# A change to a kernel

A Trainium2 kernel in Tile for eight cores. Each change is traced through the code before it is run; then its result is given, and at the end why.

## The inputs

From the reference program:

~~~python
kernel_name = 'mk_xattn_seq_d2_seqx_r4_04096b'
~~~

The reference program's inputs, by name, type and shape, before any split over the cores:

~~~text
x: bfloat16 [32, 112, 320]
ctx_2048: bfloat16 [32, 375, 512]
fside_S_0: bfloat16 [112]
L0_xattn_Wq: bfloat16 [320, 320]
L0_xattn_Wk: bfloat16 [320, 512]
L0_xattn_Wv: bfloat16 [320, 512]
L0_xattn_Wk_ip: bfloat16 [320, 512]
L0_xattn_Wv_ip: bfloat16 [320, 512]
L0_xattn_Wo: bfloat16 [320, 320]
L0_xattn_bo: bfloat16 [320]
L1_xattn_W_q: bfloat16 [320, 320]
L1_xattn_W_k: bfloat16 [512, 320]
L1_xattn_W_v: bfloat16 [512, 320]
L1_xattn_W_k_ip: bfloat16 [512, 320]
L1_xattn_W_v_ip: bfloat16 [512, 320]
L1_xattn_W_out: bfloat16 [320, 320]
L1_xattn_b_out: bfloat16 [320]
~~~

## The kernel

This version passes the check below.

~~~python
import ml_dtypes
import numpy as np
from concourse import mybir
import concourse.bass as bass
F32 = mybir.dt.float32
BF = mybir.dt.bfloat16
AF = mybir.ActivationFunctionType
ALU = mybir.AluOpType
AX = mybir.AxisListType
SH = ("core_a", "core_b", "hbm")
NB, S, C, T, E, H = 4, 112, 320, 375, 512, 20
TXT0, TXT1 = 77, 371
KP = 400
OFF = (0, 128, 192)
ROWS0 = (128, 128, 119)
ROWS1 = (128, 128, 115)
LIM0 = (4.0 * 60.0) ** 2
LIM1 = (4.0 * 37.0) ** 2
C1 = 6.0
def input_shard_spec():
    return {"x": (SH, None, None), "ctx_2048": (SH, None, None)}
def _tables():
    p = np.arange(128)
    k = p % 32
    ident = np.eye(128)
    bones = (p[:, None] // 16 == p[None, :] // 16)
    b4 = ((k >= 16) & (k < 20)) * 1.0
    def strip(cols):
        t = np.zeros((128, 72))
        for c, v in cols.items():
            t[:, c] = v
        return t
    mt = (p < 77) * 1.0
    ss = [strip({31: mt, 32: 1 - mt}), strip({32: 1.0}), strip({31: 1.0, 39: 1.0}), strip({31: 1.0}), strip({31: b4})]
    c = np.arange(32)
    def sel(f):
        return np.concatenate([f(k[:, None], c[None, :], g) for g in range(5)], 1) * 1.0
    s0 = sel(lambda r, c, g: r == 2 * g + c // 16)
    s1 = sel(lambda r, c, g: ((r == g) & (c < 16)) | ((r == 8 + g) & (c >= 16) & (c < 20)))
    s4 = sel(lambda r, c, g: (r == g) & (c >= 16) & (c < 20))
    tb = np.concatenate([bones, ident] + ss + [s0, s1, s4], 1).astype(np.float32).astype(ml_dtypes.bfloat16)
    mA = (p // 16 % 2 == 0) * 1.0
    fl = np.where((k >= 8) & (k < 13), 1e-24, 1.0)
    tf = np.stack([mA, 1 - mA, mt, 1 - mt, 0.25 * b4, 0.5 * b4, fl], 1)
    return np.ascontiguousarray(tb), np.ascontiguousarray(tf.astype(np.float32))
def kernel(tc, ins, outs):
    nc = tc.nc
    out = outs[0]
    tb_np, tf_np = _tables()
    tb_d = nc.inline_tensor(tb_np)
    tf_d = nc.inline_tensor(tf_np)
    cx = ins["ctx_2048"][:, :, :].rearrange("b t c -> (b t) c")
    xf = ins["x"][:, :, :].rearrange("b t c -> (b t) c")
    pools = []
    def pool(name, bufs=1, psum=False):
        cm = tc.psum_pool(name=name, bufs=bufs) if psum else tc.sbuf_pool(name=name, bufs=bufs)
        pools.append(cm)
        return cm.__enter__()
    shr = pool("shr", 1)
    fix = pool("fix", 1)
    cst = pool("cst")
    wk = pool("wk", 2)
    vp = pool("vp", 2)
    pp = pool("pp", 16)
    kp0 = pool("kp0", 2)
    prp = pool("prp", 6)
    psc = pool("psc", 2, True)
    pacc = pool("pacc", 1, True)
    pgen = pool("pgen", 2, True)
    def ct(shape, dt, name):
        return cst.tile(shape, dt, name=name)
    tb = ct([128, tb_np.shape[1]], BF, "tb")
    tf = ct([128, tf_np.shape[1]], F32, "tf")
    bones, ident = tb[:, 0:128], tb[:, 128:256]
    def strip(i, first):
        o = 256 + 72 * i + 31 - first
        return tb[:, o:o + 32]
    def selm(i, g):
        o = 256 + 360 + 160 * i + 32 * g
        return tb[:, o:o + 32]
    def pair_tile(name):
        return shr.tile([128, 2, 4, C], BF, name=name, tag=name)
    def wT(t, src):
        nc.sync.dma_start_transpose(t, src[:, :])
        return t
    def sqT(name, src, rows):
        t = ct([128, 3, rows], BF, name)
        nc.sync.dma_start_transpose(t[:, 0:2, :], src[:, 0:256])
        nc.sync.dma_start_transpose(t[:, 2:3, :], src[:, 192:320])
        return t
    ctxT = ct([128, 4, 1536], BF, "ctxT")
    ctxE = ct([128, 4, 16], BF, "ctxE")
    nc.gpsimd.memset(ctxT[:, :, 1500:1536], 0.0)
    def ctx_piece(a, b):
        nc.sync.dma_start_transpose(ctxT[:, :, a:b], cx[a:b, :])
    def wload(t, src):
        nc.sync.dma_start(out=t, in_=src[:, :].rearrange("(k p) c -> p k c", p=128))
        return t
    e0, e1, e2, e3 = [pair_tile(f"e{i}") for i in range(4)]
    WkT = wT(e0[:, 0], ins["L0_xattn_Wk"])
    ctx_piece(0, 384)
    WkiT = wT(e0[:, 1], ins["L0_xattn_Wk_ip"])
    nc.scalar.dma_start(out=tb[:], in_=tb_d[:, :])
    nc.scalar.dma_start(out=tf[:], in_=tf_d[:, :])
    xT = sqT("xT", xf, 448)
    WqT = sqT("WqT", ins["L0_xattn_Wq"], C)
    WviT = wT(e1[:, 0], ins["L0_xattn_Wv_ip"])
    WvT = wT(e1[:, 1], ins["L0_xattn_Wv"])
    ctx_piece(384, 768)
    wo_n = ct([128, 3, C], BF, "wo_n")
    Wo = ins["L0_xattn_Wo"]
    nc.sync.dma_start(out=wo_n[:, 0:2, :], in_=Wo[0:256, :].rearrange("(k p) c -> p k c", p=128))
    nc.sync.dma_start(out=wo_n[0:64, 2, :], in_=Wo[256:320, :])
    bo = ct([128, 3], BF, "bo")
    for i in range(3):
        nc.scalar.dma_start(out=bo[:, i:i + 1], in_=ins["L0_xattn_bo"][OFF[i]:OFF[i] + 128].unsqueeze(1))
    ctx_piece(768, 1136)
    ctx_piece(1136, 1488)
    nc.sync.dma_start_transpose(ctxE[:], cx[1484:1500, :])
    nc.vector.tensor_copy(ctxT[:, :, 1488:1500], ctxE[:, :, 4:16])
    Wki1 = wload(e2[:, 0], ins["L1_xattn_W_k_ip"])
    Wk1 = wload(e2[:, 1], ins["L1_xattn_W_k"])
    Wv1 = wload(e3[:, 0], ins["L1_xattn_W_v"])
    Wvi1 = wload(e3[:, 1], ins["L1_xattn_W_v_ip"])
    Wq1 = ct([128, 3, C], BF, "Wq1")
    nc.sync.dma_start(out=Wq1[:, 0:2, :], in_=ins["L1_xattn_W_q"][0:256, :].rearrange("(k p) c -> p k c", p=128))
    nc.sync.dma_start(out=Wq1[:, 2, :], in_=ins["L1_xattn_W_q"][192:320, :])
    Wout = ct([128, 5, C], BF, "Wout")
    nc.gpsimd.memset(Wout[:], 0.0)
    for j in range(4):
        nc.sync.dma_start(
            out=Wout[32 * j:32 * j + 16, :, :],
            in_=ins["L1_xattn_W_out"][:, :].rearrange("(g j d) c -> j d g c", j=4, d=16)[j])
    bout = ct([1, C], BF, "bout")
    nc.sync.dma_start(out=bout[:], in_=ins["L1_xattn_b_out"][:].unsqueeze(0))
    mbc = ct([128, S], BF, "mbc")
    nc.sync.dma_start(out=mbc[:], in_=ins["fside_S_0"][:].unsqueeze(0).broadcast_to([128, S]))
    KT1 = ct([128, 3, NB, KP], BF, "KT1")
    nc.gpsimd.memset(KT1[:, :, :, T:KP], 0.0)
    V1 = ct([128, NB, 3, H, 32], BF, "V1")
    nc.gpsimd.memset(V1[:, :, :, :, 20:32], 0.0)
    U = ct([128, NB, 3, T + 1], BF, "U")
    xTb = ct([128, 3, 448], BF, "xTb")
    x1T = ct([128, 3, 448], BF, "x1T")
    WoT = ct([128, 5, C], BF, "WoT")
    q2 = [ct([128, 3, NB, 2, S], BF, f"q2_{l}") for l in range(2)]
    thr = [ct([128, NB, 3], F32, f"thr{l}") for l in range(2)]
    qmx = [ct([128, NB, 3], F32, f"qmx{l}") for l in range(2)]
    res = ct([S, NB, C], BF, "res")
    def gen():
        return pgen.tile([128, 512], F32, name="gen")
    cnt = [0]
    def evac(o, i, eng=None):
        if eng is None:
            cnt[0] += 1
            eng = "a" if cnt[0] % 2 else "v"
        if eng == "a":
            nc.scalar.activation(o, i, AF.Copy)
        else:
            nc.vector.tensor_copy(o, i)
    def kproj(dst, W, b, t0, t1, mc):
        g = gen()
        n = t1 - t0
        for kc in range(4):
            nc.tensor.matmul(g[:, 0:n], W[:, kc, OFF[mc]:OFF[mc] + 128], ctxT[:, kc, b * T + t0:b * T + t1],
                             start=kc == 0, stop=kc == 3)
        nc.vector.tensor_copy(dst[:, mc, t0:t1], g[:, 0:n])
    def kproj0(dst, b, mc):
        g = gen()
        for t0, t1, W in ((0, TXT0, WkT), (TXT0, T, WkiT)):
            for kc in range(4):
                nc.tensor.matmul(g[:, t0:t1], W[:, kc, OFF[mc]:OFF[mc] + 128], ctxT[:, kc, b * T + t0:b * T + t1],
                                 start=kc == 0, stop=kc == 3)
        nc.vector.tensor_copy(dst[:, mc, 0:T], g[:, 0:T])
    def vproj(W, b, tk):
        g = gen()
        for kc in range(4):
            a = b * T + tk * 128
            nc.tensor.matmul(g[:, 0:C], ctxT[:, kc, a:a + 128], W[:, kc, :], start=kc == 0, stop=kc == 3)
        return g[:, 0:C].rearrange("p (h d) -> p h d", h=H)
    def limits(l, b, K):
        m = wk.tile([128, 3], F32, name="mabs")
        nc.vector.tensor_reduce(m[:], K[:, :, 0:T], AX.X, ALU.max, apply_absolute_value=True)
        m2 = wk.tile([128, 4], BF, name="m2")
        nc.vector.tensor_tensor(m2[:, 0:3], m[:], m[:], ALU.mult)
        g = gen()
        nc.tensor.matmul(g[:, 0:3], bones, m2[:, 0:3], start=True, stop=True)
        r = thr[l][:, b, :]
        nc.vector.tensor_scalar(r, g[:, 0:3], (1.0 / LIM0, 1.0 / LIM1)[l], 1e-20, ALU.mult, ALU.add)
        nc.vector.reciprocal(r, r)
        return r
    def qproj(l, b, W, src, lim):
        g = gen()
        for mc in range(3):
            for kc in range(3):
                lo = 64 if kc == 2 else 0
                nc.tensor.matmul(g[:, mc * S:(mc + 1) * S], W[lo:128, kc, OFF[mc]:OFF[mc] + 128],
                                 src[lo:128, kc, b * S:(b + 1) * S], start=kc == 0, stop=kc == 2)
        gq = g[:, 0:3 * S]
        sq = wk.tile([128, 3 * S], BF, name="sq")
        nc.scalar.activation(sq[:], gq, AF.Square)
        qs = wk.tile([128, 3, 2, S], BF, name="qs")
        for e in range(2):
            nc.scalar.activation(qs[:, :, e, :], gq.rearrange("p (m s) -> p m s", m=3), AF.Copy, scale=tf[:, e:e + 1])
        qn = gen()
        nc.tensor.matmul(qn[:, 0:3 * S], bones, sq[:], start=True, stop=True)
        qv = qn[:, 0:3 * S].rearrange("p (m s) -> p m s", m=3)
        gt = wk.tile([128, 3, S], BF, name="gt")
        nc.vector.tensor_tensor(gt[:], qv, lim.unsqueeze(2).broadcast_to([128, 3, S]), ALU.is_le)
        nc.vector.tensor_tensor(q2[l][:, :, b], qs[:], gt[:].unsqueeze(2).broadcast_to([128, 3, 2, S]), ALU.mult)
        nc.vector.tensor_reduce(qmx[l][:, b, :], qv, AX.X, ALU.max)
    G_MC = (0, 0, 1, 1, 2)
    G_R = (0, 2, 0, 2, 2)
    GO = (0, 2, 1, 3, 4)
    class Scores:
        def __init__(self, l):
            self.l = l
        def pair(self, b, blks, K):
            ps = psc.tile([128, 2, 512], F32, name="ps")
            p = pp.tile([128, 2, 2, 224], BF, name="p")
            n = len(blks)
            for s, (g, tk) in enumerate(blks):
                mc, r0 = G_MC[g], G_R[g]
                for r in range(2):
                    lo = 32 * (r0 + r)
                    nc.tensor.matmul(ps[:, r, s * 224:(s + 1) * 224],
                                     K[lo:lo + 32, mc, tk * 128:(tk + 1) * 128],
                                     q2[self.l][lo:lo + 32, mc, b, :, :], start=True, stop=True)
            src = ps[:, :, 0:224 * n].rearrange("p r (s q) -> p s r q", s=n)
            if self.l:
                nc.scalar.activation(p[:, 0:n], src, AF.Exp, scale=0.25, bias=mC1[:])
            else:
                nc.scalar.activation(p[:, 0:n], src, AF.Exp, scale=0.25)
            return [(k, (p, s)) for s, k in enumerate(blks)]
    mC1 = ct([128, 1], F32, "mC1")
    nc.gpsimd.memset(mC1[:], -C1)
    def pv(acc, c0, blocks, rows, stat, first=None, **kw):
        for tk in range(3):
            p, s = blocks[tk]
            n = rows[tk]
            for j in range(4):
                st = tk == 0 if first is None else (first and tk == 0)
                nc.tensor.matmul(acc[32 * j:32 * j + 32, c0:c0 + S], stat(tk, j)[0:n],
                                 p[0:n, s, j // 2, (j % 2) * S:(j % 2 + 1) * S], start=st, stop=tk == 2,
                                 tile_position=(0, 32 * j), skip_group_check=first is not None)
    def spread(i, F, g, o):
        for j in range(4):
            nc.tensor.matmul(o[32 * j:32 * j + 32], selm(i, g)[32 * j:32 * j + 32], F[32 * j:32 * j + 32, :],
                             start=True, stop=True, tile_position=(32 * j, 32 * j))
    def spread_mul(i, F, dst, other, dt=None):
        for g0, g1 in ((0, 4), (4, 5)):
            n = (g1 - g0) * S
            gx = gen()
            for g in range(g0, g1):
                spread(i, F, g, gx[:, (g - g0) * S:(g - g0 + 1) * S])
            nc.vector.tensor_tensor(dst[:, g0:g1, :], gx[:, 0:n].rearrange("p (g s) -> p g s", s=S), other[:, g0:g1, :], ALU.mult)
    GB = {0: 0, 2: 1, 1: 2, 3: 3}
    wo_e = shr.tile([128, 3, H, 2, 16], BF, name="wo_e", tag="big")
    nc.gpsimd.memset(wo_n[64:128, 2, :], 0.0)
    for cc in range(3):
        nc.gpsimd.tensor_copy(wo_e[:, cc], wo_n[:, cc].rearrange("p (h d) -> p h d", h=H).unsqueeze(2).broadcast_to([128, H, 2, 16]))
    for i in range(3):
        nc.gpsimd.tensor_scalar(xTb[:, i, :], xT[:, i, :], bo[:, i:i + 1], None, ALU.add)
    SEQ = [(0, 0), (0, 1), (0, 2), (2, 0), (2, 1), (2, 2), (1, 0), (1, 1), (1, 2), (3, 0), (3, 1), (3, 2),
           (4, 0), (4, 1), (4, 2)]
    class L0:
        def __init__(self, b):
            self.b = b
        def proj(self):
            b = self.b
            def k(mc):
                if mc == 0:
                    self.K = kp0.tile([128, 3, KP], BF, name="KT0")
                    nc.gpsimd.memset(self.K[:, :, T:KP], 0.0)
                kproj0(self.K, b, mc)
            def q():
                qproj(0, b, WqT, xT, limits(0, b, self.K))
            def v(i):
                if i == 0:
                    self.V = vp.tile([128, 3, H, 32], BF, name="V0")
                    nc.gpsimd.memset(self.V[:, 1:3, :, 0:16], 0.0)
                    nc.vector.tensor_scalar(self.V[:, 0, :, 0:16], vproj(WvT, b, 0), tf[:, 2:3], None, ALU.mult)
                elif i == 1:
                    nc.vector.tensor_scalar(self.V[:, 0, :, 16:32], vproj(WviT, b, 0), tf[:, 3:4], None, ALU.mult)
                else:
                    nc.vector.tensor_copy(self.V[:, i - 1, :, 16:32], vproj(WviT, b, i - 1))
            return [lambda i=i: k(i) for i in range(3)] + [q] + [lambda i=i: v(i) for i in range(4)]
        def steps(self):
            b = self.b
            d = {}
            def s(i):
                d.update(sc0.pair(b, SEQ[2 * i:2 * i + 2], self.K))
            def v(i):
                if i == 0:
                    self.A = pacc.tile([128, 512], F32, name="accA")
                    self.B = pacc.tile([128, 512], F32, name="accB")
                    self.pvs = wk.tile([128, 5, S], BF, name="pvs")
                g = GO[i]
                blk = [d[g, tk] for tk in range(3)]
                pv(self.B, S, blk, ROWS0, lambda tk, j: strip(0 if tk == 0 else 1, 2 * i), first=i == 0)
                if i == 4:
                    pv(self.B, 0, blk, ROWS0, lambda tk, j: self.V[:, tk, 4 * g + j, :], first=False)
                else:
                    pv(self.A, i * S, blk, ROWS0, lambda tk, j: self.V[:, tk, 4 * g + j, :])
            def e1():
                self.F = wk.tile([128, S], BF, name="F")
                zc = wk.tile([128, S], F32, name="zc")
                nc.vector.tensor_scalar(zc[:], self.B[:, S:2 * S], 1e-30, None, ALU.max)
                nc.scalar.activation(self.pvs[:, 0:4, :], self.A[:, 0:4 * S].rearrange("p (g s) -> p g s", s=S), AF.Copy)
                nc.scalar.activation(self.pvs[:, 4, :], self.B[:, 0:S], AF.Copy)
                nc.vector.reciprocal(zc[:], zc[:])
                nc.vector.tensor_copy(self.F[:], zc[:])
            def e2():
                self.o0 = wk.tile([128, 5, S], BF, name="o0")
                spread_mul(0, self.F, self.o0, self.pvs)
            def e3():
                gx = gen()
                for cc in range(3):
                    for i in range(5):
                        nc.tensor.matmul(gx[:, cc * S:(cc + 1) * S], WoT[:, GO[i], OFF[cc]:OFF[cc] + 128], self.o0[:, i, :],
                                         start=i == 0, stop=i == 4)
                nc.vector.tensor_tensor(x1T[:, :, b * S:(b + 1) * S], gx[:, 0:3 * S].rearrange("p (c s) -> p c s", c=3),
                                        xTb[:, :, b * S:(b + 1) * S], ALU.add)
            sl = [lambda i=i: s(i) for i in range(8)]
            vl = [lambda i=i: v(i) for i in range(5)]
            return sl, vl, [e1, e2, e3]
    def wo_prep():
        for g in range(5):
            t = pgen.tile([128, 1024], BF, name="gen")
            for cc in range(3):
                n = 64 if cc == 2 else 128
                nc.tensor.transpose(t[:, cc * 128:cc * 128 + n], wo_e[0:n, cc, 4 * g:4 * g + 4].rearrange("p h u d -> p (h u d)"),
                                    ident[0:n, 0:n])
            evac(WoT[:, g, :], t[:, 0:C])
    ctxS = ct([128, 4, NB, 4, 32], BF, "ctxS")
    Vip = ct([128, NB, C + 16], BF, "Vip")
    rn = ct([128, NB], F32, "rn")
    def ip_prep():
        nc.gpsimd.memset(ctxS[:], 0.0)
        sqS = shr.tile([128, 4, NB, 4, 32], BF, name="sqS", tag="big")
        nc.gpsimd.memset(sqS[:], 0.0)
        nc.gpsimd.memset(Vip[:, :, C:C + 16], 0.0)
        for kc in range(4):
            src = ctxT[:, kc, 0:1500].rearrange("p (b t) -> p b t", b=NB)[:, :, TXT1:T].unsqueeze(2).broadcast_to([128, NB, 4, 4])
            nc.gpsimd.tensor_copy(ctxS[:, kc, :, :, 16:20], src)
            nc.gpsimd.tensor_tensor(sqS[:, kc, :, :, 16:20], ctxS[:, kc, :, :, 16:20], ctxS[:, kc, :, :, 16:20], ALU.mult)
        gn = gen()
        for b in range(NB):
            for kc in range(4):
                nc.tensor.matmul(gn[:, b:b + 1], sqS[:, kc, b].rearrange("p j c -> p (j c)"), strip(3, 0)[:, 0:1],
                                 start=kc == 0, stop=kc == 3)
        nm = wk.tile([128, NB], F32, name="nm")
        nc.vector.tensor_scalar(nm[:], gn[:, 0:NB], 1e-24, None, ALU.max)
        nc.scalar.activation(nm[:], nm[:], AF.Sqrt)
        nc.vector.reciprocal(nm[:], nm[:])
        nc.vector.tensor_scalar(rn[:], nm[:], tf[:, 5:6], None, ALU.mult)
        for b in range(NB):
            g = gen()
            for kc in range(4):
                nc.tensor.matmul(g[:, 0:C], ctxS[:, kc, b].rearrange("p j c -> p (j c)"), Wvi1[:, kc, :], start=kc == 0, stop=kc == 3)
            evac(Vip[:, b, 0:C], g[:, 0:C])
    def l1_proj(b):
        def k(mc):
            kproj(KT1[:, :, b], Wk1, b, 0, TXT1, mc)
        def v(tk):
            nc.vector.tensor_copy(V1[:, b, tk, :, 0:16], vproj(Wv1, b, tk))
        def gram(k):
            g = gen()
            a = b * T + k * 128
            n = T - k * 128
            for kc in range(4):
                nc.tensor.matmul(g[:, 0:n], ctxT[:, kc, a:a + 128], ctxT[:, kc, a:a + n], start=kc == 0, stop=kc == 3)
            m = min(128, n)
            nc.vector.tensor_copy(U[:, b, k, k * 128:k * 128 + m], g[:, 0:m])
            if n > 128:
                nc.vector.tensor_scalar(U[:, b, k, (k + 1) * 128:T], g[:, 128:n], 2.0, None, ALU.mult)
            nc.gpsimd.tensor_scalar(V1[:, b, k, :, 16:20], U[:, b, k, TXT1:T].unsqueeze(1).broadcast_to([128, H, 4]),
                                    1.0 if k == 2 else 0.5, 1.0, ALU.mult, ALU.mult)
        return [lambda i=i: k(i) for i in range(3)] + [lambda i=i: v(i) for i in range(3)] + [lambda i=i: gram(i) for i in range(3)]
    def kip_proj():
        for mc in range(3):
            g = gen()
            for kc in range(4):
                nc.tensor.matmul(g[:, 0:16], Wki1[:, kc, OFF[mc]:OFF[mc] + 128],
                                 ctxT[:, kc, 0:1500].rearrange("p (b t) -> p b t", b=NB)[:, :, TXT1:T], start=kc == 0, stop=kc == 3)
            nc.vector.tensor_copy(KT1[:, mc, :, TXT1:T], g[:, 0:16].rearrange("p (b t) -> p b t", b=NB))
    class L1:
        def __init__(self, b):
            self.b = b
        def q(self):
            qproj(1, self.b, Wq1, x1T, limits(1, self.b, KT1[:, :, self.b]))
        def steps(self):
            b = self.b
            d = {}
            st = self
            def s(i):
                d.update(sc1.pair(b, SEQ[2 * i:2 * i + 2], KT1[:, :, b]))
            def v(i):
                if i == 0:
                    st.A = pacc.tile([128, 512], F32, name="accA")
                    st.B = pacc.tile([128, 512], F32, name="accB")
                    st.pvs = wk.tile([128, 5, S], BF, name="pvs")
                g = GO[i]
                blk = [d[g, tk] for tk in range(3)]
                pv(st.B, S, blk, ROWS1, lambda tk, j: strip(2, i), first=i == 0)
                if i == 4:
                    pv(st.B, 0, blk, ROWS1, lambda tk, j: V1[:, b, tk, 4 * g + j, :], first=False)
                else:
                    pv(st.A, i * S, blk, ROWS1, lambda tk, j: V1[:, b, tk, 4 * g + j, :])
            pr = {}
            def u(i, m):
                g = GO[i]
                n = ROWS1[m]
                up = gen()
                for k in range(m + 1):
                    p, sl = d[g, k]
                    kn = ROWS1[k]
                    nc.tensor.matmul(up[0:n, 0:448], U[0:kn, b, k, m * 128:m * 128 + n],
                                     p[0:kn, sl].rearrange("p r q -> p (r q)"), start=k == 0, stop=k == m)
                p, sl = d[g, m]
                t = prp.tile([128, 1, 2, 224], BF, name="pr")
                nc.vector.tensor_tensor(t[0:n, 0], up[0:n, 0:448].rearrange("p (r q) -> p r q", r=2), p[0:n, sl], ALU.mult)
                pr[i, m] = (t, 0)
            def n(i):
                pv(st.B, 2 * S, [pr[i, m] for m in range(3)], ROWS1, lambda tk, j: strip(3, 8 + i), first=False)
            def e1():
                zc = wk.tile([128, S], F32, name="zc")
                n2 = wk.tile([128, S], F32, name="n2")
                nc.vector.tensor_scalar(zc[:], st.B[:, S:2 * S], 1e-30, None, ALU.max)
                nc.scalar.activation(st.pvs[:, 0:4, :], st.A[:, 0:4 * S].rearrange("p (g s) -> p g s", s=S), AF.Copy)
                nc.scalar.activation(st.pvs[:, 4, :], st.B[:, 0:S], AF.Copy)
                nc.vector.reciprocal(zc[:], zc[:])
                nc.vector.tensor_tensor(n2[:], st.B[:, 2 * S:3 * S], zc[:], ALU.mult)
                nc.vector.tensor_tensor(n2[:], n2[:], zc[:], ALU.mult)
                nc.vector.tensor_scalar(n2[:], n2[:], tf[:, 6:7], None, ALU.max)
                nc.scalar.activation(n2[:], n2[:], AF.Sqrt)
                nc.vector.reciprocal(n2[:], n2[:])
                st.F = wk.tile([128, S], BF, name="F")
                nc.vector.tensor_tensor(st.F[:], n2[:], zc[:], ALU.mult)
            def e2():
                st.ob = wk.tile([128, 5, S], BF, name="ob")
                spread_mul(1, st.F, st.ob, st.pvs)
                st.sr = wk.tile([128, 5, S], BF, name="sr")
                nc.gpsimd.tensor_scalar(st.sr[:], st.ob[:], rn[:, b:b + 1], 1.0, ALU.mult, ALU.mult)
            def e3():
                fu = wk.tile([128, 5, S], BF, name="fu")
                for i0, i1 in ((0, 2), (2, 5)):
                    gx = gen()
                    for i in range(i0, i1):
                        mc, r0 = G_MC[GO[i]], G_R[GO[i]]
                        for j in range(4):
                            lo = 32 * (r0 + j // 2)
                            nc.tensor.matmul(gx[32 * j:32 * j + 32, (i - i0) * S:(i - i0 + 1) * S], KT1[lo:lo + 32, mc, b, TXT1 - 16:TXT1 + 16],
                                             q2[1][lo:lo + 32, mc, b, j % 2, :], start=True, stop=True, tile_position=(lo, 32 * j))
                    n = (i1 - i0) * S
                    nc.vector.scalar_tensor_tensor(fu[:, i0:i1, :].rearrange("p g s -> p (g s)"), gx[:, 0:n], tf[:, 4:5],
                                                   st.sr[:, i0:i1, :].rearrange("p g s -> p (g s)"), ALU.mult, ALU.add)
                st.pe = wk.tile([128, 5, S], BF, name="pe")
                nc.scalar.activation(st.pe[:], fu[:], AF.Exp)
            def e4():
                z4 = gen()
                for g in range(5):
                    for j in range(4):
                        nc.tensor.matmul(z4[32 * j:32 * j + 32, 0:S], strip(4, g)[32 * j:32 * j + 32], st.pe[32 * j:32 * j + 32, g, :],
                                         start=g == 0, stop=g == 4, tile_position=(32 * j, 32 * j))
                z4s = wk.tile([128, S], F32, name="z4s")
                nc.vector.tensor_scalar(z4s[:], z4[:, 0:S], 1e-30, None, ALU.max)
                nc.vector.reciprocal(z4s[:], z4s[:])
                st.F4 = wk.tile([128, S], BF, name="F4")
                nc.vector.tensor_tensor(st.F4[:], z4s[:], mbc[:], ALU.mult)
            def e5():
                st.pn = wk.tile([128, 5, S], BF, name="pn")
                spread_mul(2, st.F4, st.pn, st.pe)
                st.o1 = wk.tile([128, 5, S], BF, name="o1")
                for g0, g1 in ((0, 4), (4, 5)):
                    gi = gen()
                    for g in range(g0, g1):
                        for j in range(4):
                            h = 4 * GO[g] + j
                            nc.tensor.matmul(gi[32 * j:32 * j + 32, (g - g0) * S:(g - g0 + 1) * S], Vip[32 * j:32 * j + 32, b, 16 * h:16 * h + 32],
                                             st.pn[32 * j:32 * j + 32, g, :], start=True, stop=True, tile_position=(32 * j, 32 * j))
                    n = (g1 - g0) * S
                    nc.vector.tensor_tensor(st.o1[:, g0:g1, :], gi[:, 0:n].rearrange("p (g s) -> p g s", s=S), st.ob[:, g0:g1, :], ALU.add)
            def e6():
                go = gen()
                ov = go[0:S, 0:C]
                for g in range(5):
                    nc.tensor.matmul(ov, st.o1[:, g, :], Wout[:, GO[g], :], start=g == 0, stop=False, skip_group_check=True)
                nc.tensor.matmul(ov, one_row[:], bout[:], start=False, stop=False, skip_group_check=True)
                for kc in range(3):
                    lo = 64 if kc == 2 else 0
                    w = 64 if kc == 2 else 128
                    nc.tensor.matmul(go[0:S, kc * 128:kc * 128 + w], x1T[lo:128, kc, b * S:(b + 1) * S], ident[lo:128, lo:128],
                                     start=False, stop=kc == 2, skip_group_check=True)
                nc.scalar.activation(res[:, b, :], ov, AF.Copy)
            sl = [lambda i=i: s(i) for i in range(8)]
            vl = [lambda i=i: v(i) for i in range(5)]
            ul = [[lambda i=i, m=m: u(i, m) for m in range(3)] for i in range(5)]
            nl = [lambda i=i: n(i) for i in range(5)]
            return sl, vl, ul, nl, [e1, e2, e3, e4, e5, e6]
    one_row = ct([1, S], BF, "one_row")
    nc.gpsimd.memset(one_row[:], 1.0)
    sc0, sc1 = Scores(0), Scores(1)
    def merge(main, fill):
        k = 0
        for i, f in enumerate(main):
            f()
            while k < len(fill) and (k + 1) * len(main) <= (i + 1) * len(fill):
                fill[k]()
                k += 1
        for f in fill[k:]:
            f()
    l0 = [L0(b) for b in range(NB)]
    l1 = [L1(b) for b in range(NB)]
    for f in l0[0].proj():
        f()
    tail = []
    for b in range(NB):
        sl, vl, el = l0[b].steps()
        main = sl[0:2] + tail[0:2] + sl[2:3] + tail[2:3] + vl[0:1] + sl[3:4] + tail[3:] + vl[1:2] + sl[4:6] + vl[2:3] + sl[6:7] + vl[3:4] + sl[7:8]
        tail = vl[4:5] + el
        fill = []
        if b == 0:
            fill += [wo_prep]
        if b + 1 < NB:
            fill += l0[b + 1].proj()
        if b == 1:
            fill += [kip_proj]
        if b >= 1:
            fill += l1_proj(b - 1)
        if b == 2:
            fill += [ip_prep]
        if b == 3:
            fill += l1_proj(3) + [l1[0].q, l1[1].q]
        merge(main, fill)
    flag_i = fix.tile([1, 1], mybir.dt.int32, name="flag_i")
    allf = fix.tile([1, 8, 16], BF, name="allf")
    myf = fix.tile([1, 16], BF, name="myf")
    def flags():
        fl = wk.tile([128, 2, NB, 3], F32, name="fl")
        for l in range(2):
            nc.vector.tensor_tensor(fl[:, l], qmx[l][:], thr[l][:], ALU.is_gt)
        fr = wk.tile([128, 1], F32, name="fr")
        nc.vector.tensor_reduce(fr[:], fl[:].rearrange("p l b m -> p (l b m)"), AX.X, ALU.max)
        fb = wk.tile([128, 1], BF, name="fb")
        nc.vector.tensor_copy(fb[:], fr[:])
        g = gen()
        nc.tensor.matmul(g[0:1, 0:128], fb[:], ident, start=True, stop=True)
        nc.vector.tensor_reduce(fr[0:1], g[0:1, 0:128], AX.X, ALU.max)
        nc.vector.tensor_copy(myf[:], fr[0:1].broadcast_to([1, 16]))
    def flags_send():
        with tc.collective(replica_groups=[list(range(8))], shared_outs=[allf[:]], sems=1) as cc:
            (recv,) = cc.sems
            cc.remote_dma_broadcast_einops(allf[:], myf[:], remote_sem=recv, repeat="R p f -> S p R f")
            cc.wait_inc(recv, 16, acquire=[allf[:]])
        fr = wk.tile([1, 1], F32, name="fs")
        nc.vector.tensor_reduce(fr[:], allf[:].rearrange("p r f -> p (r f)"), AX.X, ALU.max)
        nc.vector.tensor_copy(flag_i[:], fr[:])
    tail = tail + [l1[2].q, l1[3].q, flags]
    for b in range(NB):
        sl, vl, ul, nl, el = l1[b].steps()
        t = tail + [None] * 8
        main = [sl[0], sl[1], t[0], sl[2], t[1], vl[0]] + ul[0] + [t[2], sl[3], vl[1]] + ul[1] + [nl[0], t[3], sl[4], sl[5], vl[2]] + ul[2] + \
            [nl[1], t[4], sl[6], vl[3]] + ul[3] + [nl[2], t[5], sl[7], t[6], vl[4]] + [nl[3]]
        for f in main:
            if f:
                f()
        tail = [lambda u=u: [f() for f in u] for u in [ul[4] + [nl[4]]]] + el
    for f in tail:
        f()
    every = [shr.tile([S, 8, C], BF, name=f"every{b}", tag=f"e{b}") for b in range(NB)]
    def send(src, b):
        with tc.collective(replica_groups=[list(range(8))], shared_outs=[every[b][:]], sems=1) as cc:
            (recv,) = cc.sems
            cc.remote_dma_broadcast_einops(every[b][:], src[:, b, :], remote_sem=recv, repeat="R p f -> S p R f")
            cc.wait_inc(recv, 16, acquire=[every[b][:]])
        nc.sync.dma_start(out=out[:, :, :].rearrange("(r b) s c -> b s r c", b=NB)[b], in_=every[b][:])
    flags_send()
    for b in range(NB):
        send(res, b)
    for cm in reversed(pools[2:]):
        cm.__exit__(None, None, None)
    flag = nc.values_load(flag_i[0:1, 0:1], min_val=0, max_val=1)
    with tc.If(flag > 0):
        exact_path(tc, ins, send, tb_d, tf_d)
    for cm in reversed(pools[:2]):
        cm.__exit__(None, None, None)
def exact_path(tc, ins, send, tb_d, tf_d):
    nc = tc.nc
    pools = []
    def pool(name, bufs=1, psum=False):
        cm = tc.psum_pool(name=name, bufs=bufs) if psum else tc.sbuf_pool(name=name, bufs=bufs)
        pools.append(cm)
        return cm.__enter__()
    cst = pool("x_cst")
    wk = pool("x_wk", 2)
    ps = pool("x_ps", 2, True)
    def ct(shape, name, dt=BF):
        return cst.tile(shape, dt, name="x_" + name)
    def wt(shape, name, dt=BF):
        return wk.tile(shape, dt, name="x_" + name)
    def bank(name="x_g", dt=F32):
        return ps.tile([128, 512], F32, name=name) if dt == F32 else ps.tile([128, 1024], BF, name=name)
    ident = ct([128, 128], "ident")
    nc.sync.dma_start(out=ident[:], in_=tb_d[:, 128:256])
    ones = ct([1, S], "ones")
    nc.gpsimd.memset(ones[:], 1.0)
    mask = ct([S, 1], "mask")
    nc.sync.dma_start(out=mask[:], in_=ins["fside_S_0"][:].unsqueeze(1))
    mask32 = ct([S, 1], "mask32", F32)
    nc.vector.tensor_copy(mask32[:], mask[:])
    def chunks(n):
        return [(k, min(128, n - 128 * k)) for k in range((n + 127) // 128)]
    def load(t, src, n):
        for k, m in chunks(n):
            nc.sync.dma_start(out=t[0:m, k, :], in_=src[128 * k:128 * k + m, :])
        return t
    def transposed(dst, src, r, c):
        for kr, m in chunks(r):
            for kc, n in chunks(c):
                t = bank("x_t", BF)
                nc.tensor.transpose(t[0:n, 0:m], src[0:m, kr, kc * 128:kc * 128 + n], ident[0:m, 0:m])
                nc.vector.tensor_copy(dst[0:n, kc, kr * 128:kr * 128 + m], t[0:n, 0:m])
        return dst
    def w_t(name):
        r, c = ins[name].shape
        nat = wk.tile([128, 3, E], BF, name="x_nat")
        load(nat[:, :, 0:c], ins[name], r)
        return transposed(ct([128, (c + 127) // 128, r], name), nat, r, c)
    def w_n(name):
        r, c = ins[name].shape
        return load(ct([128, (r + 127) // 128, c], name), ins[name], r)
    def row(name):
        t = ct([1, C], name)
        nc.sync.dma_start(out=t[:], in_=ins[name][:].unsqueeze(0))
        return t
    P0, P1 = "L0_xattn_W", "L1_xattn_W_"
    W0 = {n: w_t(P0 + n) for n in ("q", "k", "v", "k_ip", "v_ip", "o")}
    W1 = {n: w_n(P1 + n) for n in ("q", "k", "v", "k_ip", "v_ip", "out")}
    bias = (row("L0_xattn_bo"), row("L1_xattn_b_out"))
    res = ct([S, NB, C], "res")
    def mm(o, lhs, rhs, n):
        cs = chunks(n)
        for k, m in cs:
            nc.tensor.matmul(o, lhs(k, m), rhs(k, m), start=k == 0, stop=k == cs[-1][0])
    def head(W, act, h, n, t0, t1, name):
        g = bank()
        mm(g[0:16, 0:t1 - t0], lambda k, m: W[0:m, k, 16 * h:16 * h + 16], lambda k, m: act[0:m, k, t0:t1], n)
        o = wt([16, T], name)
        nc.vector.tensor_copy(o[:, 0:t1 - t0], g[0:16, 0:t1 - t0])
        return o[:, 0:t1 - t0]
    def natural(W, actT, t0, t1, name):
        o = wt([128, 3, C], name)
        for k, m in chunks(t1 - t0):
            g = bank()
            mm(g[0:m, 0:C], lambda kc, mc: actT[0:mc, kc, t0 + 128 * k:t0 + 128 * k + m], lambda kc, mc: W[0:mc, kc, :], E)
            nc.vector.tensor_copy(o[0:m, k, :], g[0:m, 0:C])
        return o
    def softmax(s, n, scale):
        mx = wt([S, 1], "mx", F32)
        nc.vector.tensor_reduce(mx[:], s, AX.X, ALU.max)
        nc.vector.tensor_scalar(mx[:], mx[:], -scale, None, ALU.mult)
        e = wt([S, T], "e", F32)
        z = wt([S, 1], "z", F32)
        nc.scalar.activation(e[:, 0:n], s, AF.Exp, scale=scale, bias=mx[:], accum_out=z[:])
        nc.vector.reciprocal(z[:], z[:])
        p = wt([S, 1, 384], "p")
        nc.vector.tensor_scalar(p[:, 0, 0:n], e[:, 0:n], z[:], None, ALU.mult)
        return p, transposed(wt([128, 3, S], "pT"), p, S, n)
    def finish_layer(o, W, bias, resid, dst):
        ob = wt([128, 1, C], "ob")
        nc.vector.tensor_copy(ob[0:S, 0], o)
        oT = transposed(wt([128, 3, S], "oT"), ob, S, C)
        g = bank()
        for k, m in chunks(C):
            nc.tensor.matmul(g[0:S, 0:C], oT[0:m, k, :], W[0:m, k, :], start=k == 0, stop=False)
        nc.tensor.matmul(g[0:S, 0:C], ones[:], bias[:], start=False, stop=True)
        nc.vector.tensor_tensor(dst, g[0:S, 0:C], resid, ALU.add)
    for b in range(NB):
        xn = wt([128, 1, C], "xn")
        nc.sync.dma_start(out=xn[0:S, 0, :], in_=ins["x"][b, :, :])
        cn = wt([128, 3, E], "cn")
        load(cn, ins["ctx_2048"][b, :, :], T)
        cT = transposed(wt([128, 4, T], "cT"), cn, T, E)
        xT = transposed(wt([128, 3, S], "xT"), xn, S, C)
        sets = ((0, TXT0, "k", natural(W0["v"], cT, 0, TXT0, "va")), (TXT0, T, "k_ip", natural(W0["v_ip"], cT, TXT0, T, "vb")))
        o = bank("x_o")
        for h in range(H):
            q = head(W0["q"], xT, h, C, 0, S, "q")
            pts = []
            for t0, t1, kn, V in sets:
                k = head(W0[kn], cT, h, E, t0, t1, "k")
                g = bank()
                nc.tensor.matmul(g[0:S, 0:t1 - t0], q, k, start=True, stop=True)
                _, pT = softmax(g[0:S, 0:t1 - t0], t1 - t0, 0.25)
                pts += [(pT[0:m, c, :], V[0:m, c, 16 * h:16 * h + 16]) for c, m in chunks(t1 - t0)]
            for i, (p, V) in enumerate(pts):
                nc.tensor.matmul(o[0:S, 16 * h:16 * h + 16], p, V, start=i == 0, stop=i == len(pts) - 1)
        x1 = wt([128, 1, C], "x1")
        finish_layer(o[0:S, 0:C], W0["o"], bias[0], xn[0:S, 0, :], x1[0:S, 0, :])
        xT = transposed(wt([128, 3, S], "xT"), x1, S, C)
        V = natural(W1["v"], cT, 0, TXT1, "va")
        Vi = natural(W1["v_ip"], cT, TXT1, T, "vb")
        ipn = wt([128, 1, E], "ipn")
        nc.sync.dma_start(out=ipn[0:4, 0, :], in_=ins["ctx_2048"][b, TXT1:T, :])
        sq = wt([S, E], "sq", F32)
        n2 = wt([S, 1], "n2", F32)
        nc.scalar.activation(sq[0:4], ipn[0:4, 0], AF.Square, accum_out=n2[0:4])
        nc.scalar.activation(n2[0:4], n2[0:4], AF.Sqrt)
        nc.vector.tensor_scalar(n2[0:4], n2[0:4], 1e-12, None, ALU.max)
        nc.vector.reciprocal(n2[0:4], n2[0:4])
        nc.vector.tensor_scalar(ipn[0:4, 0], ipn[0:4, 0], n2[0:4], None, ALU.mult)
        ipT = transposed(wt([128, 4, 4], "ipT"), ipn, 4, E)
        G = wt([128, 3, 4], "G")
        for c, m in chunks(TXT1):
            g = bank()
            mm(g[0:m, 0:4], lambda kc, mc: cT[0:mc, kc, 128 * c:128 * c + m], lambda kc, mc: ipT[0:mc, kc, :], E)
            nc.vector.tensor_copy(G[0:m, c, :], g[0:m, 0:4])
        o = bank("x_o")
        for h in range(H):
            q = head(W1["q"], xT, h, C, 0, S, "q")
            k = head(W1["k"], cT, h, E, 0, TXT1, "k")
            ki = head(W1["k_ip"], cT, h, E, TXT1, T, "ki")
            g = bank()
            nc.tensor.matmul(g[0:S, 0:TXT1], q, k, start=True, stop=True)
            _, pT = softmax(g[0:S, 0:TXT1], TXT1, 0.25)
            qs = bank()
            mm(qs[0:S, 0:E], lambda c, m: pT[0:m, c, :], lambda c, m: cn[0:m, c, :], TXT1)
            sq = wt([S, E], "sq", F32)
            n2 = wt([S, 1], "n2", F32)
            nc.scalar.activation(sq[:], qs[0:S, 0:E], AF.Square, accum_out=n2[:])
            nc.scalar.activation(n2[:], n2[:], AF.Sqrt)
            nc.vector.tensor_scalar(n2[:], n2[:], 1e-12, None, ALU.max)
            nc.vector.reciprocal(n2[:], n2[:])
            nc.vector.tensor_scalar(n2[:], n2[:], 2.0, None, ALU.mult)
            g = bank()
            mm(g[0:S, 0:4], lambda c, m: pT[0:m, c, :], lambda c, m: G[0:m, c, :], TXT1)
            g2 = bank()
            nc.tensor.matmul(g2[0:S, 0:4], q, ki, start=True, stop=True)
            fu = wt([S, 4], "fu", F32)
            nc.vector.tensor_scalar(fu[:], g[0:S, 0:4], n2[:], None, ALU.mult)
            nc.vector.tensor_tensor(fu[:], fu[:], g2[0:S, 0:4], ALU.add)
            pi, _ = softmax(fu[:], 4, 0.25)
            nc.vector.tensor_scalar(pi[:, 0, 0:4], pi[:, 0, 0:4], mask32[:], None, ALU.mult)
            piT = transposed(wt([128, 1, S], "piT"), pi, S, 4)
            pts = [(pT[0:m, c, :], V[0:m, c, 16 * h:16 * h + 16]) for c, m in chunks(TXT1)] + [(piT[0:4, 0, :], Vi[0:4, 0, 16 * h:16 * h + 16])]
            for i, (p, v) in enumerate(pts):
                nc.tensor.matmul(o[0:S, 16 * h:16 * h + 16], p, v, start=i == 0, stop=i == len(pts) - 1)
        finish_layer(o[0:S, 0:C], W1["out"], bias[1], x1[0:S, 0, :], res[:, b, :])
    for b in range(NB):
        send(res, b)
    for cm in reversed(pools):
        cm.__exit__(None, None, None)
~~~

## The check

Each version is built for the chip and then run in the instruction-level simulator with its race detector on. The run must end, and the outputs must be finite and agree with the reference within bounds. A version can fail by a data race, a semaphore race, a deadlock, NaN or inf, wrong values, a read of memory that it has not written, or a refusal by the build. The simulator fills memory that was never written with NaN and refuses most reads of bytes that still belong to an earlier tile. Tile gives a tile its slot at its first write; tiles of one tag take their slots in the order in which the code first writes them, while other ready work may be reordered; a deadlock over slots is found when the kernel is built.

## Change 1, to the kernel above

~~~diff
--- before.py
+++ after.py
@@ -7,6 +7,7 @@
 AF = mybir.ActivationFunctionType
 ALU = mybir.AluOpType
 AX = mybir.AxisListType
+I32 = mybir.dt.int32
 SH = ("core_a", "core_b", "hbm")
 NB, S, C, T, E, H = 4, 112, 320, 375, 512, 20
 TXT0, TXT1 = 77, 371
@@ -40,8 +41,8 @@
     s4 = sel(lambda r, c, g: (r == g) & (c >= 16) & (c < 20))
     tb = np.concatenate([bones, ident] + ss + [s0, s1, s4], 1).astype(np.float32).astype(ml_dtypes.bfloat16)
     mA = (p // 16 % 2 == 0) * 1.0
-    fl = np.where((k >= 8) & (k < 13), 1e-24, 1.0)
-    tf = np.stack([mA, 1 - mA, mt, 1 - mt, 0.25 * b4, 0.5 * b4, fl], 1)
+    fl = np.where((k >= 8) & (k < 13), 1e-12, 1.0)
+    tf = np.stack([mA, 1 - mA, mt, 1 - mt, 0.25 * b4, b4, fl], 1)
     return np.ascontiguousarray(tb), np.ascontiguousarray(tf.astype(np.float32))
 def kernel(tc, ins, outs):
     nc = tc.nc
@@ -254,7 +255,16 @@
             for g in range(g0, g1):
                 spread(i, F, g, gx[:, (g - g0) * S:(g - g0 + 1) * S])
             nc.vector.tensor_tensor(dst[:, g0:g1, :], gx[:, 0:n].rearrange("p (g s) -> p g s", s=S), other[:, g0:g1, :], ALU.mult)
-    GB = {0: 0, 2: 1, 1: 2, 3: 3}
+    def rsqrt(x, out, name):
+        shp = list(x.shape)
+        y = wk.tile(shp, F32, name=name + "y")
+        t = wk.tile(shp, F32, name=name + "t")
+        nc.vector.tensor_scalar(y[:].bitcast(I32), x.bitcast(I32), 1, None, ALU.arith_shift_right)
+        nc.vector.tensor_scalar(y[:].bitcast(I32), y[:].bitcast(I32), -1, 0x5F3759DF, ALU.mult, ALU.add)
+        for o in (y[:], out):
+            nc.vector.scalar_tensor_tensor(t[:], x, -0.5, y[:], ALU.mult, ALU.mult)
+            nc.vector.tensor_tensor(t[:], t[:], y[:], ALU.mult)
+            nc.vector.scalar_tensor_tensor(o, t[:], 1.5, y[:], ALU.add, ALU.mult)
     wo_e = shr.tile([128, 3, H, 2, 16], BF, name="wo_e", tag="big")
     nc.gpsimd.memset(wo_n[64:128, 2, :], 0.0)
     for cc in range(3):
@@ -281,9 +291,9 @@
                     nc.gpsimd.memset(self.V[:, 1:3, :, 0:16], 0.0)
                     nc.vector.tensor_scalar(self.V[:, 0, :, 0:16], vproj(WvT, b, 0), tf[:, 2:3], None, ALU.mult)
                 elif i == 1:
-                    nc.vector.tensor_scalar(self.V[:, 0, :, 16:32], vproj(WviT, b, 0), tf[:, 3:4], None, ALU.mult)
+                    nc.scalar.activation(self.V[:, 0, :, 16:32], vproj(WviT, b, 0), AF.Copy, scale=tf[:, 3:4])
                 else:
-                    nc.vector.tensor_copy(self.V[:, i - 1, :, 16:32], vproj(WviT, b, i - 1))
+                    nc.scalar.activation(self.V[:, i - 1, :, 16:32], vproj(WviT, b, i - 1), AF.Copy)
             return [lambda i=i: k(i) for i in range(3)] + [q] + [lambda i=i: v(i) for i in range(4)]
         def steps(self):
             b = self.b
@@ -334,26 +344,26 @@
             evac(WoT[:, g, :], t[:, 0:C])
     ctxS = ct([128, 4, NB, 4, 32], BF, "ctxS")
     Vip = ct([128, NB, C + 16], BF, "Vip")
-    rn = ct([128, NB], F32, "rn")
+    rn = ct([128, 2, NB * 4], F32, "rn")
+    def rn_prep():
+        sqS = wk.tile([128, 4, NB, 4], BF, name="sqS")
+        ipc = ctxT[:, :, 0:1500].rearrange("p k (b t) -> p k b t", b=NB)[:, :, :, TXT1:T]
+        nc.vector.tensor_tensor(sqS[:], ipc, ipc, ALU.mult)
+        gn = gen()
+        for kc in range(4):
+            nc.tensor.matmul(gn[:, 0:16], ones128[:], sqS[:, kc].rearrange("p b t -> p (b t)"), start=kc == 0, stop=kc == 3)
+        nm = wk.tile([128, 16], F32, name="nm")
+        nc.vector.tensor_scalar(nm[:], gn[:, 0:16], 1e-24, None, ALU.max)
+        nr = wk.tile([128, 16], F32, name="nr")
+        rsqrt(nm[:], nr[:], "nm")
+        for i in range(2):
+            nc.vector.tensor_scalar(rn[:, i], nr[:], (0.25, 0.5)[i], None, ALU.mult)
     def ip_prep():
         nc.gpsimd.memset(ctxS[:], 0.0)
-        sqS = shr.tile([128, 4, NB, 4, 32], BF, name="sqS", tag="big")
-        nc.gpsimd.memset(sqS[:], 0.0)
         nc.gpsimd.memset(Vip[:, :, C:C + 16], 0.0)
         for kc in range(4):
             src = ctxT[:, kc, 0:1500].rearrange("p (b t) -> p b t", b=NB)[:, :, TXT1:T].unsqueeze(2).broadcast_to([128, NB, 4, 4])
             nc.gpsimd.tensor_copy(ctxS[:, kc, :, :, 16:20], src)
-            nc.gpsimd.tensor_tensor(sqS[:, kc, :, :, 16:20], ctxS[:, kc, :, :, 16:20], ctxS[:, kc, :, :, 16:20], ALU.mult)
-        gn = gen()
-        for b in range(NB):
-            for kc in range(4):
-                nc.tensor.matmul(gn[:, b:b + 1], sqS[:, kc, b].rearrange("p j c -> p (j c)"), strip(3, 0)[:, 0:1],
-                                 start=kc == 0, stop=kc == 3)
-        nm = wk.tile([128, NB], F32, name="nm")
-        nc.vector.tensor_scalar(nm[:], gn[:, 0:NB], 1e-24, None, ALU.max)
-        nc.scalar.activation(nm[:], nm[:], AF.Sqrt)
-        nc.vector.reciprocal(nm[:], nm[:])
-        nc.vector.tensor_scalar(rn[:], nm[:], tf[:, 5:6], None, ALU.mult)
         for b in range(NB):
             g = gen()
             for kc in range(4):
@@ -363,7 +373,7 @@
         def k(mc):
             kproj(KT1[:, :, b], Wk1, b, 0, TXT1, mc)
         def v(tk):
-            nc.vector.tensor_copy(V1[:, b, tk, :, 0:16], vproj(Wv1, b, tk))
+            nc.scalar.activation(V1[:, b, tk, :, 0:16], vproj(Wv1, b, tk), AF.Copy)
         def gram(k):
             g = gen()
             a = b * T + k * 128
@@ -374,8 +384,8 @@
             nc.vector.tensor_copy(U[:, b, k, k * 128:k * 128 + m], g[:, 0:m])
             if n > 128:
                 nc.vector.tensor_scalar(U[:, b, k, (k + 1) * 128:T], g[:, 128:n], 2.0, None, ALU.mult)
-            nc.gpsimd.tensor_scalar(V1[:, b, k, :, 16:20], U[:, b, k, TXT1:T].unsqueeze(1).broadcast_to([128, H, 4]),
-                                    1.0 if k == 2 else 0.5, 1.0, ALU.mult, ALU.mult)
+            nc.gpsimd.tensor_tensor(V1[:, b, k, :, 16:20], U[:, b, k, TXT1:T].unsqueeze(1).broadcast_to([128, H, 4]),
+                                    rn[:, 1 if k == 2 else 0, 4 * b:4 * b + 4].unsqueeze(1).broadcast_to([128, H, 4]), ALU.mult)
         return [lambda i=i: k(i) for i in range(3)] + [lambda i=i: v(i) for i in range(3)] + [lambda i=i: gram(i) for i in range(3)]
     def kip_proj():
         for mc in range(3):
@@ -424,24 +434,16 @@
             def n(i):
                 pv(st.B, 2 * S, [pr[i, m] for m in range(3)], ROWS1, lambda tk, j: strip(3, 8 + i), first=False)
             def e1():
-                zc = wk.tile([128, S], F32, name="zc")
-                n2 = wk.tile([128, S], F32, name="n2")
-                nc.vector.tensor_scalar(zc[:], st.B[:, S:2 * S], 1e-30, None, ALU.max)
+                zz = wk.tile([128, S], F32, name="zz")
+                nc.scalar.activation(zz[:], st.B[:, S:2 * S], AF.Square, scale=tf[:, 6:7])
+                nc.vector.tensor_tensor(zz[:], st.B[:, 2 * S:3 * S], zz[:], ALU.max)
                 nc.scalar.activation(st.pvs[:, 0:4, :], st.A[:, 0:4 * S].rearrange("p (g s) -> p g s", s=S), AF.Copy)
                 nc.scalar.activation(st.pvs[:, 4, :], st.B[:, 0:S], AF.Copy)
-                nc.vector.reciprocal(zc[:], zc[:])
-                nc.vector.tensor_tensor(n2[:], st.B[:, 2 * S:3 * S], zc[:], ALU.mult)
-                nc.vector.tensor_tensor(n2[:], n2[:], zc[:], ALU.mult)
-                nc.vector.tensor_scalar(n2[:], n2[:], tf[:, 6:7], None, ALU.max)
-                nc.scalar.activation(n2[:], n2[:], AF.Sqrt)
-                nc.vector.reciprocal(n2[:], n2[:])
                 st.F = wk.tile([128, S], BF, name="F")
-                nc.vector.tensor_tensor(st.F[:], n2[:], zc[:], ALU.mult)
+                rsqrt(zz[:], st.F[:], "zr")
             def e2():
                 st.ob = wk.tile([128, 5, S], BF, name="ob")
                 spread_mul(1, st.F, st.ob, st.pvs)
-                st.sr = wk.tile([128, 5, S], BF, name="sr")
-                nc.gpsimd.tensor_scalar(st.sr[:], st.ob[:], rn[:, b:b + 1], 1.0, ALU.mult, ALU.mult)
             def e3():
                 fu = wk.tile([128, 5, S], BF, name="fu")
                 for i0, i1 in ((0, 2), (2, 5)):
@@ -454,9 +456,9 @@
                                              q2[1][lo:lo + 32, mc, b, j % 2, :], start=True, stop=True, tile_position=(lo, 32 * j))
                     n = (i1 - i0) * S
                     nc.vector.scalar_tensor_tensor(fu[:, i0:i1, :].rearrange("p g s -> p (g s)"), gx[:, 0:n], tf[:, 4:5],
-                                                   st.sr[:, i0:i1, :].rearrange("p g s -> p (g s)"), ALU.mult, ALU.add)
+                                                   st.ob[:, i0:i1, :].rearrange("p g s -> p (g s)"), ALU.mult, ALU.add)
                 st.pe = wk.tile([128, 5, S], BF, name="pe")
-                nc.scalar.activation(st.pe[:], fu[:], AF.Exp)
+                nc.scalar.activation(st.pe[:], fu[:], AF.Exp, scale=tf[:, 5:6])
             def e4():
                 z4 = gen()
                 for g in range(5):
@@ -498,6 +500,8 @@
             ul = [[lambda i=i, m=m: u(i, m) for m in range(3)] for i in range(5)]
             nl = [lambda i=i: n(i) for i in range(5)]
             return sl, vl, ul, nl, [e1, e2, e3, e4, e5, e6]
+    ones128 = ct([128, 128], BF, "ones128")
+    nc.gpsimd.memset(ones128[:], 1.0)
     one_row = ct([1, S], BF, "one_row")
     nc.gpsimd.memset(one_row[:], 1.0)
     sc0, sc1 = Scores(0), Scores(1)
@@ -514,25 +518,6 @@
     l1 = [L1(b) for b in range(NB)]
     for f in l0[0].proj():
         f()
-    tail = []
-    for b in range(NB):
-        sl, vl, el = l0[b].steps()
-        main = sl[0:2] + tail[0:2] + sl[2:3] + tail[2:3] + vl[0:1] + sl[3:4] + tail[3:] + vl[1:2] + sl[4:6] + vl[2:3] + sl[6:7] + vl[3:4] + sl[7:8]
-        tail = vl[4:5] + el
-        fill = []
-        if b == 0:
-            fill += [wo_prep]
-        if b + 1 < NB:
-            fill += l0[b + 1].proj()
-        if b == 1:
-            fill += [kip_proj]
-        if b >= 1:
-            fill += l1_proj(b - 1)
-        if b == 2:
-            fill += [ip_prep]
-        if b == 3:
-            fill += l1_proj(3) + [l1[0].q, l1[1].q]
-        merge(main, fill)
     flag_i = fix.tile([1, 1], mybir.dt.int32, name="flag_i")
     allf = fix.tile([1, 8, 16], BF, name="allf")
     myf = fix.tile([1, 16], BF, name="myf")
@@ -556,16 +541,29 @@
         fr = wk.tile([1, 1], F32, name="fs")
         nc.vector.tensor_reduce(fr[:], allf[:].rearrange("p r f -> p (r f)"), AX.X, ALU.max)
         nc.vector.tensor_copy(flag_i[:], fr[:])
-    tail = tail + [l1[2].q, l1[3].q, flags]
-    for b in range(NB):
-        sl, vl, ul, nl, el = l1[b].steps()
-        t = tail + [None] * 8
-        main = [sl[0], sl[1], t[0], sl[2], t[1], vl[0]] + ul[0] + [t[2], sl[3], vl[1]] + ul[1] + [nl[0], t[3], sl[4], sl[5], vl[2]] + ul[2] + \
-            [nl[1], t[4], sl[6], vl[3]] + ul[3] + [nl[2], t[5], sl[7], t[6], vl[4]] + [nl[3]]
-        for f in main:
-            if f:
-                f()
-        tail = [lambda u=u: [f() for f in u] for u in [ul[4] + [nl[4]]]] + el
+    fills = {
+        (0, 0): [wo_prep] + l0[1].proj() + [rn_prep],
+        (0, 1): [kip_proj] + l1_proj(0) + [l1[0].q, ip_prep],
+        (1, 0): l0[2].proj() + [l1[1].q],
+        (0, 2): l1_proj(1),
+        (1, 1): l0[3].proj() + [l1[2].q],
+        (0, 3): l1_proj(2),
+        (1, 2): l1_proj(3) + [l1[3].q, flags],
+        (1, 3): [],
+    }
+    tail = []
+    for l, b in ((0, 0), (0, 1), (1, 0), (0, 2), (1, 1), (0, 3), (1, 2), (1, 3)):
+        t = tail + [None] * (8 - len(tail))
+        if l == 0:
+            sl, vl, el = l0[b].steps()
+            main = [sl[0], sl[1], t[0], t[1], sl[2], t[2], vl[0], sl[3], t[3], vl[1], sl[4], t[4], sl[5], t[5], vl[2], sl[6], t[6], vl[3], sl[7]]
+            tail = [vl[4]] + el
+        else:
+            sl, vl, ul, nl, el = l1[b].steps()
+            main = [sl[0], sl[1], t[0], t[1], sl[2], t[2], vl[0]] + ul[0] + [t[3], sl[3], vl[1]] + ul[1] + [nl[0], t[4], sl[4], sl[5], vl[2]] + ul[2] + \
+                [nl[1], t[5], sl[6], vl[3]] + ul[3] + [nl[2], t[6], sl[7], vl[4]] + [nl[3]]
+            tail = [lambda u=ul[4] + [nl[4]]: [f() for f in u]] + el
+        merge([f for f in main if f], fills[l, b])
     for f in tail:
         f()
     every = [shr.tile([S, 8, C], BF, name=f"every{b}", tag=f"e{b}") for b in range(NB)]
~~~

### Trace

1. Inventory, in diff order.
   - Alias `I32`.
   - `tf` column 6 floor goes from 1e-24 to 1e-12; column 5 goes from `0.5 * b4` to `b4`.
   - `GB` goes; `rsqrt` arrives, with wk tiles `nmy`, `nmt`, `zry`, `zrt`.
   - L0 V evacuations for i>=1 move to ScalarE.
   - `rn` becomes [128, 2, 16]; `rn_prep` is new; `ip_prep` loses the norm and tag "big" loses `sqS`.
   - The L1 V evacuation moves to ScalarE; `V1[..., 16:20]` is now U times `rn`.
   - L1 `e1` uses Square, max and `rsqrt`; `sr` goes from `e2`; `e3` uses `st.ob` and Exp with a scale column.
   - `ones128` is added.
   - The two phase loops become one interleaved loop over eight (l, b) entries, with a `fills` table.

2. Are the new `tf` columns consistent with their readers? Old fu = 0.25·b4·gx + ob·(0.5·b4/norm). New `V1[..., 16:20]` carries U·0.25/norm for k 0 and 1, where U is doubled, and U·0.5/norm for k = 2. Both give 0.5·gram/norm. Rows 0..15 of `ob` now enter `fu`, but `AF.Exp, scale=tf[:, 5:6]` multiplies them by 0, so pe there is exp(0) = 1 as before. The algebra agrees.

3. `rsqrt` on int32 views. The shift is a raw-bit operation. The second instruction does mult -1, add 0x5F3759DF; the Trainium skill's VectorE page says the ALU is fp32 inside and integers are exact only below 2^24. Values near 1.6e9 round by about 64 units, which hardly moves a first guess. Then t = -0.5·x·y, t·y, (t + 1.5)·y, twice, the last into `out`. The relative error is a few 1e-6. For x = 0, y is about 1.3e19 and grows by 2.25, so it stays finite.

4. L1 `e1`. `strip(2, i)` puts Z at rows i and 8+i; `strip(3, 8 + i)` puts N2 at row 8+i. zz = max(N2, (fl·Z)²): rows 0..4 give Z², so 1/Z; rows 8..12 give N2 floored by 1e-24·Z², so 1/sqrt(N2). The old chain, 1/sqrt(N2/Z²) times 1/Z, is the same number. Unused rows hold 0 and come out finite, then meet zero selector weights. Only one input of the max is in PSUM. Closed.

5. `rn_prep`. The all-ones [128,128] matmul over kc 0..3 sums squares into all 128 rows of `gn[:, 0:16]`, column 4b+t. The reader takes `4 * b:4 * b + 4`. `ones128` is memset before the loop calls `rn_prep`, which comes last in `fills[0, 0]`; the first gram is in `fills[0, 1]`. `rn` is written before use.

6. ScalarE evacuations read PSUM and write bf16 SBUF, with `tf[:, 3:4]` as the scale. Legal by the PSUM page's access table. Space: `sr` and `n2` go; `zz`, `zry`, `zrt` and a few small tiles come. The net growth is well under 1 KiB.

7. The new schedule. For each `l1[b].q`, the sources are `x1T` of b, `KT1[:, :, b]` and `Wq1`. `q` calls `limits(1, self.b, KT1[:, :, self.b])`, and `limits` does `tensor_reduce(m[:], K[:, :, 0:T], ...)`, reading columns 0..374. Who writes those?
   - Columns 371..374 for all b: `kip_proj`, first in `fills[0, 1]`.
   - Columns 375..399 for all b: the memset.
   - Columns 0..370 for one b: only `kproj(KT1[:, :, b], Wk1, b, 0, TXT1, mc)`, inside `l1_proj(b)`.

8. b = 0. `fills[0, 1]` is `[kip_proj] + l1_proj(0) + [l1[0].q, ip_prep]`, 12 items. Main has 8 sl + 4 vl + 4 tail = 16 items, with `e3` of l0[0] at index 8. The q, fill index 10, goes when 11·16 <= (i+1)·12, at i = 14. So x1T and KT1 for b = 0 are both written in code order.

9. b = 1. The loop order is (0,0), (0,1), (1,0), (0,2), (1,1), (0,3), (1,2), (1,3). `fills[1, 0]` is `l0[2].proj() + [l1[1].q]`, 9 items. `fills[0, 2]` is `l1_proj(1)`, and that entry comes after (1, 0). Is there another write of `KT1[:, :, 1, 0:371]` earlier? `l1_proj(0)` captured b = 0 as its parameter, so its `k` writes slice 0 alone. `kip_proj` writes 371..374. The memset writes T:KP. L0 keys live in separate `KT0` tiles. Nothing else writes KT1.
   So `l1[1].q`, the last fill of (1, 0), reduces 3 × 375 columns of which 3 × 371 have never been written. The write comes later in code, so Tile sees a write after a read and holds the kproj copies back behind the reduce. No reordering can put the data there first.

10. b = 2 and b = 3. `fills[1, 1]` has `l1[2].q`, while `l1_proj(2)` sits in `fills[0, 3]`, the next entry: the same fault again. For b = 3, `fills[1, 2]` has `l1_proj(3)` before `l1[3].q`. Main has 33 items, with `e3` of l0[3] at index 10; q, fill index 9 of 11, goes at i = 29. That one is sound.

11. What becomes of the bytes? KT1 is in the bufs=1 pool `cst` with its own name, so its slice for b = 1 is fresh memory filled with NaN. The max over `K[:, :, 0:T]` feeds `mabs`, then `m2`, `thr[1][:, 1, :]` and the gate. The first event is the read itself, ahead of any NaN or wrong value downstream.

12. Remaining places. `scores` of (1, 1) reads KT1 of b = 1 after `l1_proj(1)` in (0, 2), so only the q step is early. `flags` follows all q steps. Tails hold at most 7 entries: L1 gives 1 + 6, main uses t[0] to t[6].

13. Weighing. The arithmetic rewrites hold. The fault certain on every schedule is the interleave: `l1[1].q` is placed one entry before `l1_proj(1)`, and `l1[2].q` before `l1_proj(2)`. The forecast is a read of never-written KT1 columns in `limits`.

Verdict before the run: it reads memory that it has not written, or goes out of bounds (chance of passing: 3 in 100).

### Result

The version read memory that it had not written, or went out of bounds.

~~~text
concourse.bass_interp.WorkerFailure: Worker process crashed during simulation: 1 (exit code 1), 2 (exit code 1), 3 (exit code 1), 4 (exit code 1), 5 (exit code 1), 6 (exit code 1), 7 (exit code 1), 8 (exit code 1)
Worker 1 raised RuntimeError: Attempt to read data for sbuf tensor KT1_180 (id: 22) accessed memory that's partially uninitialized
(The other workers' errors are in this exception's `raised`, and on stderr.)
~~~

## Trying a fix

Step 9: KT1_180 is `KT1`, and the read is the reduce in `limits`, called by `l1[1].q` in `fills[1, 0]`, before `l1_proj(1)`. Step 10's `l1[2].q` has the same slip. Each q needs its own `l1_proj` first and its scores afterwards.

~~~diff
--- before.py
+++ after.py
@@ -545,8 +545,8 @@
         (0, 0): [wo_prep] + l0[1].proj() + [rn_prep],
         (0, 1): [kip_proj] + l1_proj(0) + [l1[0].q, ip_prep],
-        (1, 0): l0[2].proj() + [l1[1].q],
-        (0, 2): l1_proj(1),
-        (1, 1): l0[3].proj() + [l1[2].q],
-        (0, 3): l1_proj(2),
+        (1, 0): l0[2].proj(),
+        (0, 2): l1_proj(1) + [l1[1].q],
+        (1, 1): l0[3].proj(),
+        (0, 3): l1_proj(2) + [l1[2].q],
         (1, 2): l1_proj(3) + [l1[3].q, flags],
         (1, 3): [],
~~~

Each q now follows all three `kproj` copies of its batch. `x1T` for b = 1 and 2 comes from tails in (1, 0) and (1, 1), before (0, 2) and (0, 3); the scores follow in (1, 1) and (1, 2). No tile is added, and q borrows its `gen` pair as before. The remaining risk is a hidden fault in the untested late `rsqrt` path or its accuracy; the recount favours a pass. Chance of passing: 84 in 100.

The patched version passed the check.

The pass confirms that placing the two q steps late removes the failing read. The patch cures the fault: every `l1[b].q` now follows its own `l1_proj(b)`, and the interleave and arithmetic of the change stay. It gives up the spare entry between each of the two q steps and the scores that need it. It did not run on a chip, and no other place needs mending.

## Why change 1 failed

The rule is the check's: no read of memory not yet written. The order that breaks it comes from the kernel's own `fills` table; a write later in the code waits for the earlier read. Before the change, all of `l1_proj(0)` to `l1_proj(3)` preceded the first L1 q step.

A chip (not run) could be harmed too: `thr`, and through it the gate on `q2` and the flag, would rest on leftover bytes rather than on the keys.

The trace in hindsight. The forecast was right. Step 9 decided it, by listing every writer of `KT1` and comparing (1, 0) with (0, 2); step 10 found the same slip for b = 2, and its finding that b = 3 is sound holds, as that entry stands unchanged in the patched version. The patched version keeps the `rsqrt`, `rn_prep` and `e1` rewrites, so its pass supports steps 2 to 6 in the simulator.

To carry over. When work lists of two layers are interleaved, list for each moved reader every writer of the full range it reads, and compare their places in the new order; Tile orders a write that comes later in the code behind the read.
